# A change to a kernel

A Trainium2 kernel in raw Bass. Each change is traced through the code before it is run; then its result is given, and at the end why.

## The inputs

From the reference program:

~~~python
kernel_name = 'mk_adaln_ffn_d2_seqx_r4_0ea196'
~~~

The reference program's inputs, by name, type and shape:

~~~text
x: float32 [8, 512, 256]
itok_B_0_8: int32 [8]
itok_B_0_7: int32 [8]
L0_cond_W1: float32 [10, 256, 64]
L0_cond_b1: float32 [10, 64]
L0_cond_W2: float32 [10, 64, 256]
L0_cond_b2: float32 [10, 256]
L0_cond_gamma: float32 [10, 256]
L0_cond_beta: float32 [10, 256]
L0_ffn_W1: float32 [1024, 256]
L0_ffn_b1: float32 [1024]
L0_ffn_W2: float32 [256, 1024]
L0_ffn_b2: float32 [256]
L1_cond_weight: float32 [8, 256, 256]
L1_cond_bias: float32 [8, 256]
L1_ffn_w1: float32 [1024, 256]
L1_ffn_conv_w: float32 [1024, 1, 3]
L1_ffn_conv_b: float32 [1024]
L1_ffn_w2: float32 [256, 1024]
~~~

## The kernel

This version passes the check below. Parts that the changes do not touch are left out, as marked.

~~~python
from contextlib import ExitStack
import numpy as np
import concourse.bass as bass
from concourse import mybir
ALU = mybir.AluOpType
ACT = mybir.ActivationFunctionType
AX_X = mybir.AxisListType.X
F32 = mybir.dt.float32
F16 = mybir.dt.float16
BF16 = mybir.dt.bfloat16
I32 = mybir.dt.int32
U16 = mybir.dt.uint16
P = 128
OFFSET = 1536.0
ROUND = float(3 << 22) + 0x6600
QMAX = 127.0
INTEGER = float(3 << 22)
CODE = 128.0
UNIT = 2.0 ** -24
QEPS = 1e-5
LN_EPS = 1e-5
def build_program(nc, t):
    B, S, D = t["x"].shape
    H = t["w1a"].shape[1]
# ... lines 25 to 27 left out
    KD = D // P
    KH = H // P
    TB = S // P
    HS = S // 2
    HH = H // 2
    PAIRS = B * TB // 2
    NW = float(H * D)
    assert TB == 4 and KD == 2 and KH == 8 and S == 512 and A == 64 and B % 2 == 0
    with ExitStack() as ctx:
        def sb(name, shape, dt=F32):
            return ctx.enter_context(nc.sbuf_tensor(name, shape, dt))
        def sem(name):
            return ctx.enter_context(nc.semaphore(name))
        def sems(name, n):
            return [sem(f"{name}{k}") for k in range(n)]
        def wait(eng, s, n):
            if isinstance(n, int) and n <= 0:
                return
            eng.wait_ge(s, n)
        psum = ctx.enter_context(nc.psum_tensor("banks", [P, 8, 512], F32))
        def bank(k, n=1):
            return psum[:, k, :] if n == 1 else psum[:, k:k + n, :]
        def bank16(k, dt):
            return psum[:, k, :].bitcast(dt)
        id32 = sb("id32", [P, P])
# ... lines 53 to 56 left out
        uncode = sb("uncode", [P, P], BF16)
# ... lines 58 to 65 left out
        ws = sb("ws", [P, 4])
# ... lines 67 to 75 left out
        w_up1 = tern[2][:, :].rearrange("p (k h) -> p k h", k=KD)
# ... lines 77 to 87 left out
        dqb = [sb(f"dqb{k}", [P, S]) for k in range(2)]
# ... lines 89 to 138 left out
        s_raw = sems("s_raw", 4)
# ... lines 140 to 143 left out
        s_tern = sems("s_tern", 4)
# ... lines 145 to 150 left out
        s_ldT = sems("s_ldT", 2)
        s_ldcb = sems("s_ldcb", 2)
        s_ldw2 = sems("s_ldw2", 2)
        s_ldx0 = sems("s_ldx0", 2)
        s_ldx = sems("s_ldx", 2)
# ... lines 156 to 166 left out
        s_nmean = sems("s_nmean", PAIR)
        s_ssq = sem("s_ssq")
        s_vare = sem("s_vare")
        s_rstd = sem("s_rstd")
        s_zg = sem("s_zg")
# ... lines 172 to 177 left out
        s_split = sems("s_split", 3)
        s_qc = sem("s_qc")
        s_zT = sem("s_zT")
        s_qT = sem("s_qT")
# ... lines 182 to 188 left out
        s_r1 = sems("s_r1", TB)
        s_q1T = sems("s_q1T", TB)
        s_dn = sem("s_dn")
        s_down = sem("s_down")
        s_x1 = sems("s_x1", PAIR)
# ... lines 194 to 204 left out
        SP2 = S + 2
        amy = sb("amy", [P, TB])
        sy = sb("sy", [P, TB])
# ... lines 208 to 216 stand in the diff
        conv = [raw_all[:, 2 * k:2 * k + 2, :].rearrange("p a (f s) -> p (a f) s", s=S) for k in range(2)]
        r2 = r1
        q2T = [q1T[k][:, :, :].bitcast(U16) for k in range(TB)]
        am2 = [sb(f"am2_{k}", [P, 1]) for k in range(TB)]
# ... lines 221 to 238 left out
        def bank_x(b):
            return 0
# ... lines 241 to 244 left out
        BANK_U = [3, 4, 7]
        KT = KH // 2
        p_ldw = sems("p_ldw", 2)
# ... lines 248 to 252 left out
        p_xT = sems("p_xT", 2)
        p_xTe = sems("p_xTe", 2)
        p_lin = sems("p_lin", 2)
        p_amy = sem("p_amy")
        p_sy = sem("p_sy")
        p_qsy = sem("p_qsy")
# ... lines 259 to 267 stand in the diff
        p_a = sem("p_a")
        p_last = sem("p_last")
        p_mid = sem("p_mid")
        p_first = sem("p_first")
        p_sum = sem("p_sum")
        p_cT = sems("p_cT", TB)
        p_silu = sems("p_silu", TB)
        p_am2 = sem("p_am2")
        p_s2 = sem("p_s2")
        p_qs2 = sems("p_qs2", TB)
        p_r2 = sems("p_r2", TB)
        p_wide = sems("p_wide", 2)
        p_wideT = sems("p_wideT", 2)
        p_wideTe = sems("p_wideTe", 2)
        p_part = sems("p_part", PAIR)
        p_q2T = sems("p_q2T", TB)
        p_dn = sems("p_dn", TB)
        p_o = sems("p_o", PAIR)
        p_st = sems("p_st", 2)
        def item(ap, n):
            return ap[bass.ds(n, 1)].squeeze(0)
        def on(op, b, *k):
            if 0 <= b < B:
                op(b, *k)
# ... lines 292 to 316 left out
        def _(sp):
            sp.dma_start(ids_sb[:, 0:B], t["ids0"]).then_inc(s_ids, 16)
            def load_adapter(b):
# ... lines 320 to 330 left out
                sp.dma_start(cw2[par][A:A + 1, :], t["cb2"][bass.ds(lang, 1), :]).then_inc(s_ldw2[par], 16)
            def load_langs():
                sp.dma_start(langs[:, :], t["ids0"].to_broadcast([L, B])).then_inc(s_langs, 16)
# ... lines 334 to 340 left out
            def transpose1(b, j):
                sp.wait_ge(s_r1[j], b + 1)
                wait(sp, s_dn, tile(b - 1, j))
                sp.dma_start_transpose(q1T[j][:, :, :].bitcast(U16), r1[j][:, :]).then_inc(s_q1T[j], 16)
            def load2(b):
                par = b % 2
                if b == 0:
                    sp.wait_ge(s_ids, 32)
                subj = sp.value_load(ids_sb[0:1, bass.ds(b + B, 1)], min_val=0, max_val=NS - 1)
                wait(sp, p_lin[1], b - 1)
                sp.dma_start(wl1[par][:, :, :], item(wl_all, subj)).then_inc(p_ldw[par], 16)
            def transpose2(b, k):
                sp.wait_ge(p_r2[k], b + 1)
                if b == 0:
                    sp.wait_ge(s_dn, tile(B - 1, k))
                wait(sp, p_dn[k], b)
                sp.dma_start_transpose(q2T[k][:, :, :], r2[k][:, :]).then_inc(p_q2T[k], 16)
# ... lines 358 to 376 stand in the diff
            def store_last(b, k):
                sp.wait_ge(p_part[k // 2], 2 * b + k % 2 + 1)
                sp.dma_start(x_out[b][:, k, :], tokens(b)[:, k, :]).then_inc(p_st[k // 2], 16)
            def slot2(s):
                once(s, B - 4, transpose2, 3, 2)
# ... lines 382 to 390 stand in the diff
                once(s, B - 4, transpose2, 4, 2)
                once(s, B - 2, transpose2, 6, 2)
                once(s, B - 4, transpose2, 4, 3)
# ... lines 394 to 406 left out
            def first():
                load_first_rows(); load_langs(); load_affine(); load_adapter(0); load_weights(0); load_adapter(1)
                load_ids(); load_weights(1); load_adapter(2); load_adapter(3); load_weights(2); load_weights(3)
                load_table(); load_taps(); transpose1(0, 0); transpose1(0, 1); load_adapter(4); load2(0)
                transpose1(0, 2); transpose1(0, 3); load_adapter(5); transpose1(1, 0); load_adapter(6)
                transpose1(1, 1); transpose1(1, 2); transpose1(1, 3); load2(1); transpose1(2, 0); transpose1(2, 1)
# ... lines 413 to 424 stand in the diff
                store_last(7, 1); store_last(7, 2); store_last(7, 3)
            run(first, slot2, ending)
            sp.wait_ge(p_st[0], 16 * (B + 1))
            sp.wait_ge(p_st[1], 16 * (B + 1))
        @block.scalar
        def _(act):
            def load_first_tokens(p):
                act.dma_start(tokens(0)[:, 2 * p:2 * p + 2, :], x_tiles[0][:, 2 * p:2 * p + 2, :]).then_inc(s_ldx0[p], 16)
            def load_identity():
                act.dma_start(id32[:, :], t["ident"]).then_inc(s_ldid, 16)
# ... lines 435 to 440 left out
            def load_bias2():
                act.dma_start(b2f[:, :], t["b2a"].to_broadcast([P, D])).then_inc(s_ldb2, 16)
            act.wait_ge(s_ones, 1)
            act.activation(tiny[:, :], ones[:, 0:1], ACT.Gelu)
            def scaled_weights(n):
                act.wait_ge(s_wsc, 2 * n + 2)
                act.activation(raw[n], raw[n], ACT.Copy, scale=iws[:, n:n + 1], bias=INTEGER).then_inc(s_wround, 1)
            def ternary(n):
                act.wait_ge(s_wclip, n)
                act.activation(tern[n][:, :], raw[n], ACT.Copy, bias=-INTEGER).then_inc(s_tern[n], 1)
            def identities():
                act.wait_ge(s_ldid, 16)
                act.activation(id16[:, :], id32[:, :], ACT.Copy)
                act.activation(idb[:, :], id32[:, :], ACT.Copy).then_inc(s_ident, 1)
# ... lines 455 to 458 left out
            def bias_leading():
                act.wait_ge(s_wsc, 2)
                act.wait_ge(s_ldb1, 48)
                act.activation(bias9b[:, :], b1row[:, :], ACT.Copy, scale=iws[:, 0:1]).then_inc(s_b1, 1)
            def bias_scaled():
                act.wait_ge(s_b1, 1)
                act.activation(b1row[:, :], b1row[:, :], ACT.Copy, scale=iws[:, 0:1]).then_inc(s_b1, 1)
            def bias_middle():
                act.wait_ge(s_b1, 3)
                act.activation(bias9b[64:P, :], b1rest[64:P, :], ACT.Copy).then_inc(s_b1, 1)
# ... lines 469 to 476 left out
            def adapter_hidden(b):
# ... lines 478 to 480 left out
                for h in range(2):
                    rows = slice(h * A, (h + 1) * A)
                    ins = act.activation(hT[0:A, h * HS:(h + 1) * HS], bank(bank_hidden(b))[rows, 0:HS], ACT.Relu,
                                         bias=cb1[b % 2][rows, 0:1])
                ins.then_inc(s_relu, 1)
            def affine_columns():
                act.wait_ge(s_gbc, 1)
                act.activation(affineT[:, :, :], columns, ACT.Copy).then_inc(s_gbT, 1)
            def squares(b, p):
# ... lines 490 to 494 left out
                ins.then_inc(s_ssq, 1)
# ... lines 496 to 501 left out
            def untranspose_z(b, p):
# ... lines 503 to 506 left out
                act.activation(qcT[p][:, :, :].rearrange("p a c -> p (a c)"),
                               bank16(BANK_QT, BF16)[:, 512:768], ACT.Copy).then_inc(s_qT, 1)
            def gelu(b, j):
                p = j // 2
                act.wait_ge(s_up, tile(b, j))
                act.wait_ge(s_dqz, pair(b, p))
                wait(act, *before(s_r1, b, j, 2))
                act.activation(g1[j % 2][:, :], bank(BANK_UP + 2 * (j % 2), 2), ACT.Gelu,
                               scale=dqz[p][:, j % 2:j % 2 + 1]).then_inc(s_gelu, 1)
            def round1(b, j):
                act.wait_ge(s_qs1, tile(b, j))
                wait(act, s_q1T[j], 16 * b)
                act.activation(r1[j][:, :], g1[j % 2][:, :], ACT.Copy, scale=qs1[j % 2][:, 0:1],
                               bias=CODE).then_inc(s_r1[j], 1)
            def dequant_down1(b, k):
                act.wait_ge(s_dn, tile(b, 2 + k))
                act.wait_ge(s_dq1, pair(b, 1))
                wait(act, s_x1[1], b)
                act.activation(down[:, k, :], bank(BANK_DN)[:, k * D:(k + 1) * D], ACT.Copy,
                               scale=dq1[1][:, k:k + 1]).then_inc(s_down, 1)
            def lead(b, k):
                act.wait_ge(p_xT[k], b + 1)
                wait(act, p_lin[k], b)
                act.activation(x2T[:, 2 * k:2 * k + 2, :, :].rearrange("p a k c -> p (a k c)"),
                               bank(bank_x(b)), ACT.Copy).then_inc(p_xTe[k], 1)
            def round_y(b, k):
                wait(act, p_yT, 16 * b)
                act.wait_ge(p_qsy, b + 1)
                for a in range(2):
# ... lines 536 to 546 stand in the diff
                if g == 0:
                    act.wait_ge(s_const, 32)
                    act.wait_ge(p_pad, 1)
                act.activation(bank(BANK_U[g % 3]), apad[:, f, 2:S + 2], ACT.Copy,
                               scale=taps[:, f, 2:3]).then_inc(p_last, 1)
            def silu(b, k):
                act.wait_ge(p_cT[k], b + 1)
                if wide_bits(b, k):
                    act.wait_ge(p_cT[TB - 1], b)
                else:
                    if b == 0 and k < 2:
                        act.wait_ge(s_r1[k + 2], B)
                    wait(act, p_r2[(k + 2) % TB], b + 1 if k >= 2 else b)
                act.activation(silu_out(b, k), bank(bank_c(b, k), 2), ACT.Silu).then_inc(p_silu[k], 1)
            def round2(b, k):
                act.wait_ge(p_qs2[k], b + 1)
                if b == 0:
                    act.wait_ge(s_q1T[k], 16 * B)
                wait(act, p_q2T[k], 16 * b)
                act.activation(r2[k][:, :], silu_out(b, k), ACT.Copy, scale=qs2[k][:, 0:1],
                               bias=CODE).then_inc(p_r2[k], 1)
            def round_wide(k):
                act.wait_ge(p_qs2[k], B)
                act.activation(wide[k][:, 0:HH], silu_out(B - 1, k)[:, 0:HH], ACT.Copy, scale=qs2[k][:, 0:1],
                               bias=ROUND).then_inc(p_wide[0], 1)
            def untranspose_wide(k):
                act.wait_ge(p_wideT[0], k - 1)
                wait(act, p_dn[k], B - 1)
                act.activation(wideT[k][:, 0:KT, :].rearrange("p f c -> p (f c)"),
                               bank16(BANK_W[k, 0], F16)[:, 0:KT * P], ACT.Copy, bias=-OFFSET).then_inc(p_wideTe[0], 1)
            def dequant2(b, k):
                act.wait_ge(p_dn[k], b + 1)
                act.wait_ge(p_dq2, pair(b, k // 2))
                wait(act, p_o[k // 2], b)
                act.activation(down2_out[:, k, :], bank(BANK_D2)[:, (k % 2) * D:(k % 2 + 1) * D], ACT.Copy,
                               scale=dq2[k // 2][:, k % 2:k % 2 + 1]).then_inc(p_part[k // 2], 1)
            def slot2(s):
                on(silu, s - 2, 0)
                on(round2, s - 3, 3)
                on(last_tap, s - 1, 3)
                on(last_tap, s - 1, 4)
                on(silu, s - 2, 1)
# ... lines 589 to 600 stand in the diff
                on(round2, s - 2, 1)
                on(last_tap, s, 0)
                on(silu, s - 2, 3)
                on(last_tap, s, 1)
                on(last_tap, s, 2)
                on(dequant2, s - 2, 0)
                on(lead, s + 1, 1)
            def first():
# ... lines 609 to 622 left out
                squares(5, 1); round_z(4, 1); ternary(3); gelu(3, 2); untranspose_z(4, 0); dequant_down1(2, 0)
                load_tokens(7); gelu(3, 3); squares(6, 0); dequant_down1(2, 1); untranspose_z(4, 1); adapter_hidden(7)
                round_z(5, 0); gelu(4, 0); squares(6, 1); gelu(4, 1); gelu(4, 2); round_z(5, 1); untranspose_z(5, 0)
                dequant_down1(3, 0); squares(7, 0); gelu(4, 3); dequant_down1(3, 1); untranspose_z(5, 1); gelu(5, 0)
                lead(0, 0); gelu(5, 1); round_z(6, 0); lead(0, 1); squares(7, 1); untranspose_z(6, 0); gelu(5, 2)
# ... lines 628 to 640 stand in the diff
                round_wide(2); dequant2(6, 3); untranspose_wide(2); round_wide(3); untranspose_wide(3)
            run(first, slot2, ending)
        @block.gpsimd
        def _(pool):
# ... lines 645 to 648 left out
            pool.memset(uncode[:, :], -CODE * UNIT).then_inc(s_uncode, 1)
# ... lines 650 to 658 left out
            def bias_table():
                pool.wait_ge(s_ldid, 16)
                pool.tensor_tensor(subjects[:, :], id32[:, 32:32 + NS], id32[:, 64:64 + NS], ALU.add).then_inc(s_subj, 1)
                pool.wait_ge(s_subj, 1)
                pool.tensor_tensor(subjects[:, :], subjects[:, :], id32[:, 96:96 + NS], ALU.add).then_inc(s_subj, 1)
# ... lines 664 to 672 left out
            def negative_mean(b, p):
                pool.wait_ge(s_xx, pair(b, p))
                wait(pool, s_ssq, pair(b - 1, p))
                wait(pool, s_zg, pair(b - 1, p))
                pool.tensor_scalar(nmean[p][:, :], sums[p][:, :], -1.0 / D, 0.0, ALU.mult, ALU.add) \
                    .then_inc(s_nmean[p], 1)
            def inverse_deviation(b, p):
                pool.wait_ge(s_ssq, pair(b, p))
# ... lines 681 to 685 left out
            def residual(b, p):
# ... lines 687 to 690 left out
                pool.tensor_tensor(xs[:, n, :, :], xs[:, n, :, :],
                                   b2f[:, :].unsqueeze(1).to_broadcast([P, 2, D]), ALU.add).then_inc(s_xb, 1)
            def split_scales(b, p):
# ... lines 694 to 696 left out
                pool.tensor_copy(parts[0], qsz[p][:, :].unsqueeze(2).to_broadcast([P, 2, 3])).then_inc(s_split[0], 1)
# ... lines 698 to 700 left out
                pool.tensor_copy(parts[1], qsr1[:, :].unsqueeze(2).to_broadcast([P, 2, 3])).then_inc(s_split[2], 1)
                pool.wait_ge(s_split[2], pair(b, p))
                pool.tensor_tensor(parts[2], qsr1[:, :].unsqueeze(2).to_broadcast([P, 2, 3]),
                                   qc[:, :, 1:2, 1].to_broadcast([P, 2, 3]), ALU.subtract).then_inc(s_qc, 1)
            def scale_of_up1(b, p):
# ... lines 706 to 709 left out
                pool.tensor_scalar(dqz[p][:, :], sz[p][:, :], ws[:, 0:1], 0.0, ALU.mult, ALU.add).then_inc(s_dqz, 1)
# ... lines 711 to 725 left out
            def add_down1(b):
# ... lines 727 to 729 left out
                pool.tensor_tensor(xs[:, n, :, :], xs[:, n, :, :], down[:, :, :], ALU.add).then_inc(s_x1[1], 1)
            def column_sums(n):
                w = w_dn0 if n == 1 else w_dn1
                pool.wait_ge(s_tern[n], 1)
                wait(pool, s_colsum, n // 2)
                pool.tensor_tensor(colpart[:, :, :], w[:, 0:4, :], w[:, 4:8, :], ALU.add).then_inc(s_colpart, 1)
                pool.wait_ge(s_colpart, n)
                pool.tensor_tensor(colpart[:, 0:2, :], colpart[:, 0:2, :], colpart[:, 2:4, :], ALU.add) \
                    .then_inc(s_colpart, 1)
# ... lines 739 to 747 stand in the diff
                pool.tensor_scalar(dq2[p][:, :], s2[p][:, :], ws[:, 3:4], 1.0 if wide_bits(b, 2 * p) else 1.0 / UNIT,
                                   ALU.mult, ALU.mult) \
                    .then_inc(p_dq2, 1)
            def middle_tap(b, f):
                pool.wait_ge(p_a, KH * b + f + 1)
                if b == 0:
                    pool.wait_ge(s_const, 32)
                    pool.wait_ge(s_tern[3], 1)
                    pool.wait_ge(s_wsum, 4)
                if f < TURNED:
                    wait(pool, p_sum, TB * b + f // 2 - 1)
                    out = mid[f // 2 % 2][:, f % 2, :]
                else:
                    wait(pool, p_cT[TB - 1], b - 1)
                    out = mid_last[b % 2][:, :]
                pool.tensor_scalar(out, apad[:, f, 1:S + 1], taps[:, f, 1:2],
                                   convb[:, f:f + 1], ALU.mult, ALU.add).then_inc(p_mid, 1)
            def tap_sum(b, q):
                c = conv[b % 2]
                n = min(2, TURNED - 2 * q)
                pool.wait_ge(p_first, KH * b + 2 * q + n)
                pool.wait_ge(p_mid, KH * b + 2 * q + n)
                pool.tensor_tensor(c[:, 2 * q:2 * q + n, :], c[:, 2 * q:2 * q + n, :],
                                   mid[q % 2][:, 0:n, :], ALU.add).then_inc(p_sum, 1)
            def round2(b, k):
                pool.wait_ge(p_qs2[k], b + 1)
                if b == 0:
                    pool.wait_ge(s_q1T[k], 16 * B)
                wait(pool, p_q2T[k], 16 * b)
                pool.tensor_scalar(r2[k][:, :], silu_out(b, k), qs2[k][:, 0:1], CODE, ALU.mult, ALU.add) \
                    .then_inc(p_r2[k], 1)
# ... lines 779 to 848 left out
        def _(dve):
# ... lines 850 to 854 left out
            def weight_scale(n):
# ... lines 856 to 861 left out
                dve.reciprocal(iws[:, n:n + 1], ws[:, n:n + 1]).then_inc(s_wsc, 1)
            def ternary(n):
# ... lines 864 to 867 left out
                dve.scalar_tensor_tensor(out=tern[n][:, :], in0=raw[n], scalar=thr[:, n:n + 1],
                                         in1=lowb, op0=ALU.is_gt, op1=ALU.subtract).then_inc(s_tern[n], 1)
# ... lines 870 to 872 left out
            def add_adapted(b, p):
# ... lines 874 to 878 left out
                wait(dve, s_zg, pair(b - 1, p))
                wait(dve, s_ssq, pair(b - 1, p))
# ... lines 881 to 886 left out
            def centre(b, p):
# ... lines 888 to 893 left out
                ins.then_inc(s_zg, 1)
            def normalise(b, p):
                dve.wait_ge(s_zg, pair(b, p))
# ... lines 897 to 917 left out
            def absmax1(b, j):
                dve.wait_ge(s_gelu, tile(b, j))
                dve.tensor_reduce(am1[j % 2][:, :], g1[j % 2][:, :], AX_X, ALU.max, apply_absolute_value=True) \
                    .then_inc(s_am1, 1)
            def scale1(b, j):
                dve.wait_ge(s_am1, tile(b, j))
                wait(dve, s_dq1, pair(b - 1, j // 2))
                dve.tensor_scalar(s1[j // 2][:, j % 2:j % 2 + 1], am1[j % 2][:, :], QEPS, 1.0 / QMAX, ALU.max, ALU.mult) \
                    .then_inc(s_s1, 1)
            def inverse1(b, j):
                dve.wait_ge(s_s1, tile(b, j))
                wait(dve, *before(s_r1, b, j, 2))
                dve.reciprocal(qs1[j % 2][:, :], s1[j // 2][:, j % 2:j % 2 + 1]).then_inc(s_qs1, 1)
            def final1(b, k):
                dve.wait_ge(s_dn, tile(b, k))
                dve.wait_ge(s_xb, pair(b, 0))
                dve.wait_ge(s_dq1, pair(b, 0))
                dve.scalar_tensor_tensor(out=xs[:, PAIR * b, k, :], in0=bank(BANK_DN)[:, k * D:(k + 1) * D],
                                         scalar=dq1[0][:, k:k + 1], in1=xs[:, PAIR * b, k, :],
                                         op0=ALU.mult, op1=ALU.add).then_inc(s_x1[0], 1)
            def pads():
                dve.wait_ge(s_const, 32)
                dve.memset(apad[:, :, 0:1], 0.0)
                dve.memset(apad[:, :, S + 1:S + 2], 0.0).then_inc(p_pad, 1)
# ... lines 942 to 945 left out
            def scale_y(b):
                wait(dve, p_dqy, b)
# ... lines 948 to 951 left out
            def inverse_y(b):
                dve.wait_ge(p_sy, b + 1)
                wait(dve, p_ry[0], b)
                wait(dve, p_ry[1], b)
# ... lines 956 to 965 stand in the diff
                wait(dve, p_cT[TB - 1], b - 1)
                dve.scalar_tensor_tensor(out=conv[b % 2][:, f, :], in0=apad[:, f, 0:S],
                                         scalar=taps[:, f, 0:1], in1=bank(BANK_U[(KH * b + f) % 3]),
                                         op0=ALU.mult, op1=ALU.add).then_inc(p_first, 1)
# ... lines 970 to 978 left out
            def inverse2(b, k):
                dve.wait_ge(p_s2, TB * b + k + 1)
                wait(dve, p_r2[k], b)
                dve.reciprocal(qs2[k][:, :], s2[k // 2][:, k % 2:k % 2 + 1]).then_inc(p_qs2[k], 1)
            def final2(b, k):
                dve.wait_ge(p_dn[k], b + 1)
                dve.wait_ge(p_dq2, pair(b, k // 2))
                dve.scalar_tensor_tensor(out=tokens(b)[:, k, :], in0=bank(BANK_D2)[:, (k % 2) * D:(k % 2 + 1) * D],
                                         scalar=dq2[k // 2][:, k % 2:k % 2 + 1], in1=tokens(b)[:, k, :],
                                         op0=ALU.mult, op1=ALU.add).then_inc(p_part[k // 2], 1)
            def untranspose_wide(k):
                dve.wait_ge(p_wideT[1], k - 1)
                wait(dve, p_dn[k], B - 1)
                dve.tensor_scalar(wideT[k][:, KT:KH, :].rearrange("p f c -> p (f c)"),
                                  bank16(BANK_W[k, 1], F16)[:, 0:KT * P], OFFSET, None, ALU.subtract).then_inc(p_wideTe[1], 1)
# ... lines 994 to 1026 left out
            def first():
# ... lines 1028 to 1053 left out
                normalise(6, 1); absmax_z(6, 1); absmax1(5, 0); inverse_z(6, 0); final1(4, 0); scale1(5, 0)
                absmax1(5, 1); inverse1(5, 0); centre(7, 0); scale_z(6, 1); scale1(5, 1); inverse_z(6, 1)
                final1(4, 1); normalise(7, 0); inverse1(5, 1); absmax1(5, 2); absmax_z(7, 0); scale1(5, 2)
                scale_z(7, 0); inverse1(5, 2); inverse_z(7, 0); centre(7, 1); normalise(7, 1); absmax_z(7, 1)
                absmax1(5, 3); scale1(5, 3); inverse1(5, 3); scale_z(7, 1); absmax1(6, 0); scale1(6, 0)
# ... lines 1059 to 1065 stand in the diff
                first_tap(0, 5); inverse1(7, 2); absmax_y(2, 0); scale1(7, 3); first_tap(0, 6); first_tap(0, 7)
                absmax_y(2, 1); dequant(1, 0); dequant(1, 1); dequant(1, 2); inverse1(7, 3); scale_y(2)
                first_tap(1, 0); inverse_y(2); first_tap(1, 1); dequant(1, 3); first_tap(1, 2); absmax2(0, 0)
                scale2(0, 0); final1(7, 0); first_tap(1, 3); dequant(1, 4); dequant(1, 5); inverse2(0, 0)
                dequant(1, 6); first_tap(1, 4); absmax2(0, 1); final1(7, 1); scale2(0, 1); absmax2(0, 2)
# ... lines 1071 to 1081 left out
        def _(pe):
# ... lines 1083 to 1138 left out
            def transpose_z(b, p):
                if b == 0:
                    pe.wait_ge(s_ident, 2)
                pe.wait_ge(s_rz, pair(b, p))
                pe.wait_ge(s_qc, pair(b, p))
                wait(pe, s_qT, pair(b, p - 1))
                r16 = rz[:, :, :].bitcast(F16)
                for k in range(2):
                    for c in range(KD):
                        pe.transpose(bank16(BANK_QT, F16)[:, (k * KD + c) * P:(k * KD + c + 1) * P],
                                     r16[:, k, 2 * c * P:2 * (c + 1) * P:2], id16[:, :])
                for k in range(2):
                    ins = pe.transpose(bank16(BANK_QT, BF16)[:, 512 + k * P:512 + (k + 1) * P],
                                       qc[:, k, :, :].rearrange("p i j -> p (i j)"), idb[:, :])
                ins.then_inc(s_zT, 1)
            def up1(b, j):
                p, k = j // 2, j % 2
                if b == 0:
                    pe.wait_ge(s_tern[0], 1)
                    pe.wait_ge(s_b1, 5)
                    if j > 0:
                        pe.wait_ge(s_wsc, 4)
                    if j < 2:
                        pe.wait_ge(s_xx, pair(j, 1))
                pe.wait_ge(s_qT, pair(b, p))
                wait(pe, s_gelu, tile(b, j - 2))
                for m in range(2):
                    o = bank(BANK_UP + 2 * k + m)
                    for c in range(KD):
                        pe.matmul(o, qT[p][:, k, c, :], w_up0[:, c, m * 512:(m + 1) * 512], start=(c == 0), stop=False)
                    ins = pe.matmul(o, qcT[p][:, k, :], bias9b[:, m * 512:(m + 1) * 512], start=False, stop=True)
                ins.then_inc(s_up, 1)
            def down1(b, j):
                k = j % 2
                if b == 0:
                    pe.wait_ge(s_tern[1], 1)
                    pe.wait_ge(s_uncode, 1)
                    pe.wait_ge(s_colsum, 1)
                pe.wait_ge(s_q1T[j], 16 * (b + 1))
                if j == 0:
                    wait(pe, s_down, 2 * b)
                elif j <= 2:
                    pe.wait_ge(s_x1[0], 2 * b + j)
                else:
                    pe.wait_ge(s_down, 2 * b + 1)
                o = bank(BANK_DN)[:, k * D:(k + 1) * D]
                for c in range(KH):
                    pe.matmul(o, q1T[j][:, c, :].bitcast(F16), w_dn0[:, c, :], start=(c == 0), stop=False)
                ins = pe.matmul(o, uncode[:, :], colsum[1][:, :], start=False, stop=True)
                ins.then_inc(s_dn, 1)
            def transpose_x(b, k):
                pe.wait_ge(s_x1[k], 2 * b + 2 if k == 0 else b + 1)
                if k == 0:
# ... lines 1192 to 1198 stand in the diff
                    for j in range(KD):
                        c = (a * KD + j) * P
                        ins = pe.transpose(bank(bank_x(b))[:, c:c + P], tokens(b)[:, 2 * k + a, j * P:(j + 1) * P],
                                           id32[:, :])
                ins.then_inc(p_xT[k], 1)
            def linear(b, k):
                par = b % 2
                pe.wait_ge(p_xTe[k], b + 1)
                pe.wait_ge(p_ldw[par], 16 * (b // 2 + 1))
                if k == 0:
                    if b == 0:
# ... lines 1210 to 1215 stand in the diff
                    pe.wait_ge(s_ids, 32)
                    pe.wait_ge(s_subj, 2)
                    pe.wait_ge(s_table, 4)
                subj = pe.value_load(ids_sb[0:1, bass.ds(b + B, 1)], min_val=0, max_val=NS - 1)
                for a in range(2):
                    for j in range(KD):
                        pe.matmul(bank(bank_y(b, k))[:, a * D:(a + 1) * D], x2T[:, 2 * k + a, j, :],
                                        wl1[par][:, j, :], start=(j == 0), stop=False)
                    ins = pe.matmul(bank(bank_y(b, k))[:, a * D:(a + 1) * D],
# ... lines 1225 to 1240 stand in the diff
                    pe.wait_ge(p_sum, TB * (b + 1))
                    pe.wait_ge(p_first, KH * (b + 1))
                    pe.wait_ge(p_mid, KH * (b + 1))
                    if b == 0:
                        pe.wait_ge(s_gelu, tile(B - 1, TB - 1))
                if b < B - 1:
                    if k == 0:
                        wait(pe, p_silu[TB - 1], b)
                    else:
                        pe.wait_ge(p_silu[k - 1], b + 1)
                elif k == 0:
                    pe.wait_ge(p_silu[TB - 1], b)
                elif k == 1:
                    pe.wait_ge(p_first, KH * B)
# ... lines 1255 to 1266 left out
            def down2(b, k):
# ... lines 1268 to 1282 left out
                else:
                    pe.wait_ge(p_q2T[k], 16 * (b + 1))
                    for f in range(KH):
                        pe.matmul(o, q2T[k][:, f, :].bitcast(F16), w_dn1[:, f, :], start=(f == 0), stop=False)
                    ins = pe.matmul(o, uncode[:, :], colsum[3][:, :], start=False, stop=True)
                ins.then_inc(p_dn[k], 1)
# ... lines 1289 to 1295 stand in the diff
                    pe.wait_ge(p_ry[0], B)
                else:
                    pe.wait_ge(p_silu[2], B)
                bits = wide[k][:, :].bitcast(F16)
# ... lines 1300 to 1304 left out
            def keep_busy2(i):
                for _ in range(2):
                    pe.matmul(bank(2)[:, 0:P], ones[:, :], ones[:, :], start=True, stop=True)
# ... lines 1308 to 1314 stand in the diff
                on(transpose_x, s + 1, 1)
                on(up, s, 2)
                on(down2, s - 2, 0)
                on(linear, s + 1, 0)
                on(transpose_conv, s - 1, 0)
                on(up, s, 3)
                on(up, s, 4)
                on(linear, s + 1, 1)
                on(transpose_conv, s - 1, 1)
                on(up, s, 5)
# ... lines 1325 to 1331 stand in the diff
                adapter_out(1, 1); weight_total(1); keep_busy(4); keep_busy(5); transpose_z(0, 0); adapter_in(2)
                keep_busy(6); affine_rows(1); adapter_out(2, 0); up1(0, 0); up1(0, 1); keep_busy(7); transpose_z(0, 1)
                adapter_out(2, 1); keep_busy(8); up1(0, 2); up1(0, 3); affine_rows(2); weight_total(2); keep_busy(9)
                keep_busy(10); adapter_in(3); keep_busy(11); transpose_z(1, 0); adapter_out(3, 0); down1(0, 0)
                up1(1, 0); transpose_z(1, 1); adapter_out(3, 1); up1(1, 1); weight_total(3); down1(0, 1)
# ... lines 1337 to 1339 left out
                down1(1, 3); adapter_out(5, 1); transpose_z(3, 1); up1(3, 0); up1(3, 1); affine_rows(5); adapter_in(6)
                down1(2, 0); adapter_out(6, 0); transpose_z(4, 0); down1(2, 1); up1(3, 2); adapter_out(6, 1)
                up1(3, 3); down1(2, 2); up1(4, 0); down1(2, 3); transpose_z(4, 1); adapter_in(7); down1(3, 0)
                affine_rows(6); adapter_out(7, 0); up1(4, 1); down1(3, 1); up1(4, 2); transpose_z(5, 0); up1(4, 3)
                down1(3, 2); adapter_out(7, 1); down1(3, 3); up1(5, 0); transpose_z(5, 1); transpose_x(0, 0)
# ... lines 1345 to 1355 stand in the diff
                transpose_x(4, 0)
            def ending():
                transpose_conv(7, 3); keep_busy2(0); down2(6, 2); keep_busy2(1); keep_busy2(2); down2(6, 3)
                keep_busy2(3); transpose_wide(2, 0); down2(7, 0); transpose_wide(2, 1); keep_busy2(4); down2(7, 1)
                keep_busy2(5); transpose_wide(3, 0); down2(7, 2); transpose_wide(3, 1); down2(7, 3)
            run(first, slot2, ending)
def kernel(x, itok_B_0_8, itok_B_0_7, L0_cond_W1, L0_cond_b1, L0_cond_W2, L0_cond_b2, L0_cond_gamma,
# ... lines 1363 to 1369 left out
    B, S, D = x.shape
# ... lines 1371 to 1401 left out
~~~

## The check

Each version is built for the chip and then run in the instruction-level simulator with its race detector on. The run must end, and the outputs must be finite and agree with the reference within bounds. A version can fail by a data race, a semaphore race, a deadlock, NaN or inf, wrong values, a read of memory that it has not written, or a refusal by the build. The simulator fills memory that was never written with NaN and refuses most reads of bytes that still belong to an earlier tile.

## Change 1, to the kernel above

~~~diff
--- before.py
+++ after.py
@@ -208,9 +208,8 @@
         qsy = sb("qsy", [P, TB])
         dqy = sb("dqy", [P, TB])
         ry = sb("ry", [P, TB, D], U16)
-        ryT = sb("ryT", [P, TB, KD, P], U16)
-        yT = [sb(f"yT{k}", [P, TB, KD, P], BF16) for k in range(2)]
-        dqy_rows = nc.dram_tensor("dqy_rows", [B, S], F32, kind="Internal").ap()
+        ryT = [sb(f"ryT{k}", [P, TB, KD, P], U16) for k in range(2)]
+        low_up = sb("low_up", [P, KH])
         mid_last = [sb(f"mid_last{k}", [P, S]) for k in range(2)]
         TURNED = KH - 1
         apad = sb("apad", [P, KH, SP2])
@@ -259,9 +258,10 @@
         p_dqy = sem("p_dqy")
         p_ry = sems("p_ry", 2)
         p_yT = sem("p_yT")
-        p_yTe = sem("p_yTe")
-        p_row = sem("p_row")
-        p_dqb = sems("p_dqb", 2)
+        p_bc = sem("p_bc")
+        p_bce = sem("p_bce")
+        p_low = sem("p_low")
+        p_lowe = sem("p_lowe")
         p_pad = sem("p_pad")
         s_uncode = sem("s_uncode")
         p_up = sem("p_up")
@@ -358,19 +358,9 @@
             def transpose_y(b):
                 sp.wait_ge(p_ry[0], b + 1)
                 sp.wait_ge(p_ry[1], b + 1)
-                wait(sp, p_yTe, b)
-                sp.dma_start_transpose(ryT[:, :, :, :].rearrange("p k j c -> p (k j) c"),
+                wait(sp, p_up, KH * (b - 1))
+                sp.dma_start_transpose(ryT[b % 2][:, :, :, :].rearrange("p k j c -> p (k j) c"),
                                        ry[:, :, :].rearrange("p k d -> p (k d)")).then_inc(p_yT, 16)
-            def store_scales(b):
-                sp.wait_ge(p_dqy, b + 1)
-                sp.dma_start(dqy_rows[b].rearrange("(k p) -> p k", p=P), dqy[:, :], allow_slow_non_contiguous=True).then_inc(p_row, 16)
-            def load_scales(b):
-                sp.wait_ge(p_row, 16 * (b + 1))
-                if b == 0:
-                    sp.wait_ge(s_zg, PAIRS)
-                    sp.wait_ge(s_ssq, PAIRS)
-                wait(sp, p_a, KH * (b - 1))
-                sp.dma_start(dqb[b % 2][:, :], dqy_rows[bass.ds(b, 1), :].to_broadcast([P, S])).then_inc(p_dqb[b % 2], 16)
             def store2(b, p):
                 sp.wait_ge(p_o[p], b + 1)
                 sp.dma_start(x_out[b][:, 2 * p:2 * p + 2, :], tokens(b)[:, 2 * p:2 * p + 2, :]).then_inc(p_st[p], 16)
@@ -382,9 +372,7 @@
                 once(s, B - 4, transpose2, 3, 3)
                 on(store2, s - 5, 1)
                 on(store2, s - 4, 0)
-                on(store_scales, s + 2)
                 on(transpose_y, s + 2)
-                on(load_scales, s + 2)
                 on(transpose2, s, 0)
                 on(transpose2, s, 1)
                 once(s, B - 3, transpose2, 5, 2)
@@ -413,12 +401,12 @@
                 load_adapter(7); transpose1(2, 2); transpose1(2, 3); transpose1(3, 0); transpose1(3, 1)
                 transpose1(3, 2); transpose1(3, 3); transpose1(4, 0); transpose1(4, 1); transpose1(4, 2)
                 transpose1(4, 3); transpose1(5, 0); transpose1(5, 1); transpose1(5, 2); transpose1(5, 3); load2(2)
-                store_scales(0); transpose1(6, 0); transpose1(6, 1); transpose_y(0); load_scales(0); transpose1(6, 2)
-                transpose1(6, 3); transpose1(7, 0); load2(3); store_scales(1); transpose_y(1); load_scales(1)
-                transpose1(7, 1); transpose1(7, 2); load2(4); store_scales(2); transpose_y(2); transpose1(7, 3)
-                load_scales(2); transpose2(0, 0); load2(5); transpose2(0, 1); transpose2(0, 2); store_scales(3)
-                transpose2(0, 3); transpose_y(3); load_scales(3); transpose2(1, 0); transpose2(1, 1); transpose2(1, 2)
-                transpose2(1, 3); store_scales(4); transpose_y(4); load2(6); load_scales(4); transpose2(2, 0)
+                transpose1(6, 0); transpose1(6, 1); transpose_y(0); transpose1(6, 2)
+                transpose1(6, 3); transpose1(7, 0); load2(3); transpose_y(1)
+                transpose1(7, 1); transpose1(7, 2); load2(4); transpose_y(2); transpose1(7, 3)
+                transpose2(0, 0); load2(5); transpose2(0, 1); transpose2(0, 2)
+                transpose2(0, 3); transpose_y(3); transpose2(1, 0); transpose2(1, 1); transpose2(1, 2)
+                transpose2(1, 3); transpose_y(4); load2(6); transpose2(2, 0)
                 transpose2(2, 1); transpose2(2, 2); transpose2(2, 3); load2(7)
             def ending():
                 store2(4, 1); store2(5, 0); store2(5, 1); store2(6, 0); store_last(7, 0); store2(6, 1)
@@ -536,11 +524,13 @@
                     ins = act.activation(ry[:, 2 * k + a, :], bank(bank_y(b, k))[:, a * D:(a + 1) * D], ACT.Copy,
                                          scale=qsy[:, 2 * k + a:2 * k + a + 1], bias=CODE)
                 ins.then_inc(p_ry[k], 1)
-            def lead_q(b):
-                act.wait_ge(p_yT, 16 * (b + 1))
-                wait(act, p_up, KH * (b - 1))
-                act.activation(yT[b % 2][:, :, :, :].rearrange("p k j c -> p (k j c)"),
-                               ryT[:, :, :, :].rearrange("p k j c -> p (k j c)"), ACT.Copy, bias=-CODE).then_inc(p_yTe, 1)
+            def lead_scales(b):
+                act.wait_ge(p_bc, b + 1)
+                if b == 0:
+                    act.wait_ge(s_zg, PAIRS)
+                    act.wait_ge(s_ssq, PAIRS)
+                wait(act, p_a, KH * (b - 1))
+                act.activation(dqb[b % 2][:, :], bank(bank_x(b)), ACT.Copy).then_inc(p_bce, 1)
             def last_tap(b, f):
                 g = KH * b + f
                 act.wait_ge(p_a, g + 1)
@@ -589,12 +579,12 @@
                 on(round_y, s, 0)
                 on(round_y, s, 1)
                 on(dequant2, s - 3, 1)
+                on(lead_scales, s)
                 on(last_tap, s - 1, 5)
                 on(round2, s - 2, 0)
                 on(last_tap, s - 1, 6)
                 on(dequant2, s - 3, 2)
                 on(silu, s - 2, 2)
-                on(lead_q, s)
                 on(last_tap, s - 1, 7)
                 on(lead, s + 1, 0)
                 on(dequant2, s - 3, 3)
@@ -628,13 +618,13 @@
                 round_z(6, 1); dequant_down1(4, 0); gelu(5, 3); untranspose_z(6, 1); dequant_down1(4, 1); gelu(6, 0)
                 round_z(7, 0); gelu(6, 1); round_y(0, 0); round_y(0, 1); gelu(6, 2); untranspose_z(7, 0)
                 round_z(7, 1); dequant_down1(5, 0); gelu(6, 3); gelu(7, 0); dequant_down1(5, 1); untranspose_z(7, 1)
-                lead_q(0); gelu(7, 1); lead(1, 0); gelu(7, 2); last_tap(0, 0); last_tap(0, 1); lead(1, 1)
-                last_tap(0, 2); last_tap(0, 3); round_y(1, 0); last_tap(0, 4); round_y(1, 1); last_tap(0, 5)
-                lead(2, 0); gelu(7, 3); dequant_down1(6, 0); last_tap(0, 6); lead(2, 1); lead_q(1)
+                lead_scales(0); gelu(7, 1); lead(1, 0); gelu(7, 2); last_tap(0, 0); last_tap(0, 1); lead(1, 1)
+                last_tap(0, 2); last_tap(0, 3); round_y(1, 0); last_tap(0, 4); round_y(1, 1); lead_scales(1); last_tap(0, 5)
+                lead(2, 0); gelu(7, 3); dequant_down1(6, 0); last_tap(0, 6); lead(2, 1)
                 dequant_down1(6, 1); last_tap(0, 7); last_tap(1, 0); last_tap(1, 1); last_tap(1, 2); silu(0, 0)
-                round_y(2, 0); round_y(2, 1); last_tap(1, 3); lead(3, 0); silu(0, 1); last_tap(1, 4); round2(0, 0)
+                round_y(2, 0); round_y(2, 1); lead_scales(2); last_tap(1, 3); lead(3, 0); silu(0, 1); last_tap(1, 4); round2(0, 0)
                 silu(0, 2); last_tap(1, 5); last_tap(1, 6); lead(3, 1); round2(0, 1); dequant_down1(7, 0); silu(0, 3)
-                last_tap(1, 7); lead_q(2); dequant_down1(7, 1); last_tap(2, 0); dequant2(0, 0); last_tap(2, 1)
+                last_tap(1, 7); dequant_down1(7, 1); last_tap(2, 0); dequant2(0, 0); last_tap(2, 1)
                 last_tap(2, 2)
             def ending():
                 round2(6, 3); silu(7, 0); silu(7, 1); dequant2(6, 1); silu(7, 2); silu(7, 3); dequant2(6, 2)
@@ -739,9 +729,9 @@
                 pool.wait_ge(s_colpart, n + 1)
                 pool.tensor_tensor(colsum[n][:, :], colpart[:, 0, :], colpart[:, 1, :], ALU.add).then_inc(s_colsum, 1)
             def spread_of_up(b):
-                wait(pool, p_row, 16 * b)
+                wait(pool, p_bc, b)
                 pool.wait_ge(p_sy, b + 1)
-                pool.tensor_scalar(dqy[:, :], sy[:, :], ws[:, 2:3], 0.0, ALU.mult, ALU.add).then_inc(p_dqy, 1)
+                pool.tensor_scalar(dqy[:, :], sy[:, :], ws[:, 2:3], 1.0 / UNIT, ALU.mult, ALU.mult).then_inc(p_dqy, 1)
             def scale_of_down(b, p):
                 wait(pool, p_part[p], 2 * b)
                 pool.wait_ge(p_s2, tile(b, 2 * p + 1))
@@ -956,10 +946,16 @@
                 dve.reciprocal(qsy[:, :], sy[:, :]).then_inc(p_qsy, 1)
             def dequant(b, f):
                 dve.wait_ge(p_up, KH * b + f + 1)
-                dve.wait_ge(p_dqb[b % 2], 16 * (b // 2 + 1))
+                dve.wait_ge(p_bce, b + 1)
+                if b == 0 and f == 0:
+                    dve.wait_ge(p_lowe, 1)
                 wait(dve, p_mid, KH * (b - 1) + f + 1)
-                dve.tensor_tensor(apad[:, f, 1:S + 1], bank(BANK_U[(KH * b + f) % 3]), dqb[b % 2][:, :], ALU.mult) \
-                    .then_inc(p_a, 1)
+                dve.scalar_tensor_tensor(out=apad[:, f, 1:S + 1], in0=bank(BANK_U[(KH * b + f) % 3]),
+                                         scalar=low_up[:, f:f + 1], in1=dqb[b % 2][:, :],
+                                         op0=ALU.add, op1=ALU.mult).then_inc(p_a, 1)
+            def low_copy():
+                dve.wait_ge(p_low, 1)
+                dve.tensor_copy(low_up[:, :], bank(2)[:, 0:KH]).then_inc(p_lowe, 1)
             def first_tap(b, f):
                 dve.wait_ge(p_last, KH * b + f + 1)
                 dve.wait_ge(p_a, KH * b + f + 1)
@@ -1059,7 +1055,7 @@
                 absmax_y(0, 0); inverse_z(7, 1); inverse1(6, 0); absmax_y(0, 1); final1(5, 0); scale_y(0)
                 inverse_y(0); absmax1(6, 1); scale1(6, 1); inverse1(6, 1); final1(5, 1); absmax1(6, 2); scale1(6, 2)
                 inverse1(6, 2); absmax1(6, 3); scale1(6, 3); inverse1(6, 3); absmax1(7, 0); scale1(7, 0)
-                inverse1(7, 0); final1(6, 0); absmax1(7, 1); final1(6, 1); scale1(7, 1); dequant(0, 0); inverse1(7, 1)
+                inverse1(7, 0); final1(6, 0); absmax1(7, 1); final1(6, 1); scale1(7, 1); low_copy(); dequant(0, 0); inverse1(7, 1)
                 dequant(0, 1); first_tap(0, 0); dequant(0, 2); first_tap(0, 1); absmax_y(1, 0); first_tap(0, 2)
                 dequant(0, 3); absmax_y(1, 1); scale_y(1); inverse_y(1); dequant(0, 4); first_tap(0, 3); dequant(0, 5)
                 dequant(0, 6); first_tap(0, 4); absmax1(7, 2); dequant(0, 7); absmax1(7, 3); scale1(7, 2)
@@ -1192,7 +1188,7 @@
                     if b == 0:
                         pe.wait_ge(s_xx, PAIRS)
                     else:
-                        pe.wait_ge(p_ry[1], b)
+                        pe.wait_ge(p_bce, b)
                 else:
                     pe.wait_ge(p_xTe[0], b + 1)
                 for a in range(2):
@@ -1210,6 +1206,7 @@
                         pe.wait_ge(s_z, PAIRS)
                     elif b == 1:
                         pe.wait_ge(s_qT, PAIRS)
+                        pe.wait_ge(p_lowe, 1)
                     else:
                         pe.wait_ge(p_ry[0], b)
                 if b == 0 and k == 0:
@@ -1225,16 +1222,32 @@
                                     subjects[:, bass.ds(subj, 1)].to_broadcast([P, P]), table[:, :],
                                     start=False, stop=True)
                 ins.then_inc(p_lin[k], 1)
+            def spread_scales(b):
+                pe.wait_ge(p_dqy, b + 1)
+                pe.wait_ge(p_ry[1], b + 1)
+                for k in range(TB):
+                    ins = pe.transpose(bank(bank_x(b))[:, k * P:(k + 1) * P],
+                                       dqy[:, k:k + 1].to_broadcast([P, P]), id32[:, :])
+                ins.then_inc(p_bc, 1)
+            def low_columns():
+                pe.wait_ge(s_tern[2], 1)
+                pe.wait_ge(s_uncode, 1)
+                pe.wait_ge(s_qT, PAIRS)
+                for f in range(KH):
+                    for k in range(KD):
+                        ins = pe.matmul(bank(2)[:, f:f + 1], w_up1[:, k, f * P:(f + 1) * P], uncode[:, 0:1],
+                                        start=(k == 0), stop=(k == KD - 1))
+                ins.then_inc(p_low, 1)
             def up(b, f):
                 if b == 0 and f == 0:
                     pe.wait_ge(s_gelu, tile(B - 1, TB - 2))
                     pe.wait_ge(s_tern[2], 1)
-                pe.wait_ge(p_yTe, b + 1)
+                pe.wait_ge(p_yT, 16 * (b + 1))
                 g = KH * b + f
                 wait(pe, p_first, g - 2)
                 for k in range(KD):
                     ins = pe.matmul(bank(BANK_U[g % 3]), w_up1[:, k, f * P:(f + 1) * P],
-                                    yT[b % 2][:, :, k, :], start=(k == 0), stop=(k == KD - 1))
+                                    ryT[b % 2][:, :, k, :].bitcast(F16), start=(k == 0), stop=(k == KD - 1))
                 ins.then_inc(p_up, 1)
             def transpose_conv(b, k):
                 if k == 0:
@@ -1289,7 +1302,7 @@
             def transpose_wide(k, h):
                 pe.wait_ge(p_wide[h], k - 1)
                 if (k, h) == (2, 0):
-                    pe.wait_ge(p_ry[1], B)
+                    pe.wait_ge(p_bce, B)
                 elif (k, h) == (2, 1):
                     pe.wait_ge(p_first, KH * B)
                 elif (k, h) == (3, 0):
@@ -1308,7 +1321,9 @@
             def slot2(s):
                 on(up, s - 1, 7)
                 on(down2, s - 3, 2)
+                on(spread_scales, s)
                 on(down2, s - 3, 3)
+                on(transpose_x, s + 1, 0)
                 on(transpose_conv, s - 2, 3)
                 on(up, s, 0)
                 on(up, s, 1)
@@ -1325,7 +1340,6 @@
                 on(down2, s - 2, 1)
                 on(up, s, 6)
                 on(transpose_conv, s - 1, 2)
-                on(transpose_x, s + 2, 0)
             def first():
                 keep_busy(0); adapter_in(0); affine_columns(); affine_rows(0); adapter_out(0, 0); adapter_out(0, 1)
                 weight_total(0); adapter_in(1); keep_busy(1); keep_busy(2); keep_busy(3); adapter_out(1, 0)
@@ -1345,11 +1359,11 @@
                 up1(5, 1); down1(4, 0); up1(5, 2); affine_rows(7); transpose_x(0, 1); down1(4, 1); transpose_z(6, 0)
                 up1(5, 3); down1(4, 2); up1(6, 0); down1(4, 3); up1(6, 1); transpose_z(6, 1); linear(0, 0)
                 linear(0, 1); down1(5, 0); up1(6, 2); down1(5, 1); transpose_z(7, 0); up1(6, 3); down1(5, 2)
-                up1(7, 0); transpose_x(1, 0); transpose_z(7, 1); down1(5, 3); up1(7, 1); down1(6, 0); up1(7, 2)
-                down1(6, 1); transpose_x(1, 1); up(0, 0); up(0, 1); up(0, 2); linear(1, 0); up(0, 3); linear(1, 1)
-                up(0, 4); up(0, 5); up1(7, 3); down1(6, 2); up(0, 6); transpose_x(2, 0); transpose_x(2, 1); up(0, 7)
+                up1(7, 0); spread_scales(0); transpose_z(7, 1); down1(5, 3); up1(7, 1); down1(6, 0); up1(7, 2)
+                down1(6, 1); transpose_x(1, 0); transpose_x(1, 1); up(0, 0); up(0, 1); up(0, 2); low_columns(); linear(1, 0); up(0, 3); linear(1, 1)
+                up(0, 4); up(0, 5); up1(7, 3); down1(6, 2); up(0, 6); spread_scales(1); transpose_x(2, 0); transpose_x(2, 1); up(0, 7)
                 linear(2, 0); down1(6, 3); linear(2, 1); up(1, 0); up(1, 1); up(1, 2); transpose_conv(0, 0); up(1, 3)
-                down1(7, 0); transpose_conv(0, 1); up(1, 4); up(1, 5); transpose_x(3, 0); down1(7, 1); up(1, 6)
+                down1(7, 0); transpose_conv(0, 1); up(1, 4); up(1, 5); spread_scales(2); transpose_x(3, 0); down1(7, 1); up(1, 6)
                 transpose_x(3, 1); transpose_conv(0, 2); linear(3, 0); up(1, 7); down1(7, 2); transpose_conv(0, 3)
                 linear(3, 1); down1(7, 3); up(2, 0); up(2, 1); down2(0, 0); up(2, 2); transpose_conv(1, 0); up(2, 3)
                 down2(0, 1); up(2, 4); transpose_conv(1, 1); up(2, 5); transpose_conv(1, 2); up(2, 6)
~~~

### Trace

1. The diff, in order.
- Buffers: ryT becomes two buffers, low_up [P, 8] is new, and yT and the DRAM dqy_rows go.
- Semaphores: p_bc, p_bce, p_low and p_lowe replace p_yTe, p_row and p_dqb.
- SP: transpose_y writes ryT[b % 2] after p_up. store_scales and load_scales go, also from the slot and the lists.
- ACT: lead_q becomes lead_scales, which copies bank 0 into dqb[b % 2]. Its place in the slot and the lists moves.
- Pool: spread_of_up waits p_bc and folds in 1/UNIT.
- DVE: dequant becomes a scalar_tensor_tensor with low_up. low_copy reads bank 2 and is listed before dequant(0, 0).
- PE: transpose_x(b, 0) waits p_bce instead of p_ry[1]; linear(1, 0) gains p_lowe; spread_scales and low_columns are new; up reads ryT bitcast to F16 after p_yT; transpose_wide(2, 0) waits p_bce.
- PE order: the slot gains spread_scales(s) and transpose_x(s + 1, 0) and loses transpose_x(s + 2, 0). Lists in first() are edited.

2. Is the arithmetic the same? ry holds q + 128 in U16, and the F16 view of it is (q + 128) * 2^-24. up gives the sum of w * (q + 128) * UNIT. low_columns gives the sum of w * (-128 * UNIT), as uncode is -CODE * UNIT. Their sum is UNIT * sum(w * q), and dqy carries ws / UNIT. The output row of low_columns is h within f, as in up, so low_up[:, f:f+1] fits. Values agree.

3. Does spread_scales lay the scales out correctly? A transpose is in.T @ identity. With dqy[:, k:k+1] broadcast to [P, P], each output row holds the 128 token scales of tile k, and four tiles fill 512 columns, which is one bank of fp32. The layout is p within k, as in the removed DRAM view.

4. Can ryT be overwritten while up reads it? transpose_y(b) waits `p_up, KH * (b - 1)`. For b = 2 that is 8, all of up(0); for b = 7 it is 48, all of up(5). The buffer of b - 2 is free then. ry itself is kept by round_y's `wait(act, p_yT, 16 * b)`, which also prevents two transposes from sharing p_yT counts in flight. Closed.

5. Can dqb be overwritten early? lead_scales(b) waits `p_a, KH * (b - 1)`: for b = 2 that is 8, the dequants of b = 0. For b = 0 the s_zg and s_ssq waits moved over from load_scales. dequant(b) waits p_bce >= b + 1. Closed.

6. Bank 2 for low_columns: it waits `s_qT, PAIRS` (16), low_copy waits p_low, and linear(1, 0) waits `p_lowe, 1`. In a start=(k == 0) pair the two matmuls of one f are adjacent, so clearing bits for the next f loses no data. low_up is written before dequant(0, 0) reads it, with `p_lowe` awaited. bank_y is left out, but the waits in linear match a use of bank 2 from b = 1.

7. Does first() hang early? PE: spread_scales(0) waits p_ry[1] >= 1, met by round_y(0, 1). ACT lead_scales(0) then raises p_bce to 1, and transpose_x(1, 0) passes. up(0, 0) waits s_gelu for tile (7, 2). gelu(7, 2) follows lead(1, 0), whose transpose_x(1, 0) now precedes up(0, 0). up(0, 2) needs p_first 0, so low_columns is reached before DVE stops at low_copy. No cycle here.

8. spread_scales(1) stands after up(0, 6), which needs p_first 4. first_tap(0, 3) needs last_tap(0, 3), which stands ahead of lead_scales(1) on ACT. p_bce reaches 2, then transpose_x(2, 0) passes. spread_scales(2) stands after up(1, 5), which needs p_first 11. That is first_tap(1, 2), fed by last_tap(1, 2), ahead of lead_scales(2). p_bce reaches 3 and transpose_x(3, 0) passes. The pool's order is left out; nothing printed contradicts p_dqy arriving.

9. Where does first() hand over to the slots on PE? The last printed line of the edited list is `down2(0, 1); up(2, 4); transpose_conv(1, 1); up(2, 5); transpose_conv(1, 2); up(2, 6)`. The slot opens with `on(up, s - 1, 7)`, so the first slot must be s = 3, giving up(2, 7). ACT agrees: its first() ends at last_tap(2, 2), and slot 3 runs last_tap(2, 3).

10. In the old slot the last item was `on(transpose_x, s + 2, 0)`. For s = 2, which first() plays, that is transpose_x(4, 0). The kernel listing shows `transpose_x(4, 0)` on its own line after lines 1345 to 1355, just before `def ending()`. Does the diff remove it? The last hunk is -1345,11: seven context lines and four removed lines, covering 1345 to 1355. Line 1356 is outside it, so transpose_x(4, 0) still closes first().

11. What does that call wait for now? With b = 4 and k = 0 it runs `pe.wait_ge(p_bce, b)`, p_bce >= 4. p_bce gets 1 per lead_scales. The fourth is lead_scales(3), which waits `p_bc, b + 1` = 4. p_bc gets its fourth increment from spread_scales(3). The edited list of first() holds spread_scales(0), (1) and (2) only; spread_scales(3) comes from `on(spread_scales, s)` in slot 3, behind transpose_x(4, 0) on the same PE queue.

12. Can another increment satisfy it? p_bce is raised only in lead_scales and p_bc only in spread_scales. PE instructions of one stream run in order, and the wait blocks the stream. PE waits for ACT's lead_scales(3), and ACT waits for a PE instruction behind the blocked one. The old wait, p_ry[1] >= 4, had no such dependence on a later PE item. Slot 3 would also issue transpose_x(4, 0) a second time, raising p_xT[0] once too often, but that point is never reached.

13. The remaining place, transpose_wide(2, 0) waiting p_bce >= B, comes in the ending and would be satisfied by lead_scales(7).

14. Ranking: values, buffer reuse and bank 2 hold as far as printed. The PE wait for p_bce 4 at the end of first() cannot be met on any schedule, since its producer, lead_scales(3) on ACT, waits for spread_scales(3), which sits behind it on the same PE queue. The forecast is a deadlock after p_bce has reached 3.

Verdict before the run: it deadlocks (chance of passing: 4 in 100).

### Result

The version deadlocked.

~~~text
DeadlockException: Deadlock detected!
simulate(): machine quiescent with 13 timeline(s) still parked — deadlock:
  Core 0: ACT waits for PE, PE waits for ACT.
  Core 0: ACT is stuck at I-1290 (EventSemaphore, just before kernel.py:533): p_bc (Sem204) is 3 and must be >= 4. PE I-5796 (Matmult, kernel.py:1229) would add 1, but comes 21 instructions after I-5772, where PE is stuck; 4 more instructions would add to it.
  Core 0: PE is stuck at I-5772 (Matmult, kernel.py:1197): p_bce (Sem205) is 3 and must be >= 4. ACT I-1291 (Activation, kernel.py:533) would add 1, but comes 1 instruction after I-1290, where ACT is stuck; 4 more instructions would add to it.
  Core 0: DVE is stuck at I-3693 (EventSemaphore, just before kernel.py:963): p_last (Sem212) is 21 and must be >= 22. ACT I-1293 (Activation, kernel.py:540) would add 1, but comes 2 instructions after I-1290, where ACT is stuck; 42 more instructions would add to it.
  Core 0: SP is stuck at I-503 (EventSemaphore, just before kernel.py:357): p_r20 (Sem230) is 1 and must be >= 2. PL I-2676 (TensorScalarPtr, kernel.py:767) would add 1, but comes 183 instructions after I-2396, where PL is stuck; 6 more instructions would add to it.
  Core 0: PL is stuck at I-2396 
~~~

## Trying a fix

Steps 10 to 12 found it: PE I-5772 is the leftover `transpose_x(4, 0)` closing `first()`, wanting p_bce 4 at 3, while ACT I-1290, `lead_scales(3)`, wants p_bc 4 from `spread_scales(3)`, 21 instructions behind. Slot 3 already issues that call, so the leftover must go.

~~~diff
--- before.py
+++ after.py
@@ -1368,5 +1368,4 @@
                 linear(3, 1); down1(7, 3); up(2, 0); up(2, 1); down2(0, 0); up(2, 2); transpose_conv(1, 0); up(2, 3)
                 down2(0, 1); up(2, 4); transpose_conv(1, 1); up(2, 5); transpose_conv(1, 2); up(2, 6)
-                transpose_x(4, 0)
             def ending():
                 transpose_conv(7, 3); keep_busy2(0); down2(6, 2); keep_busy2(1); keep_busy2(2); down2(6, 3)
~~~

PE now goes from `up(2, 6)` to slot 3, where `spread_scales(3)` precedes the only `transpose_x(4, 0)`, so p_bc and p_bce reach 4 and p_xT[0] rises once per batch. The remaining risk is the left-out Pool order: `spread_of_up(3)` must not sit behind work that needs `last_tap(2, 5)`, which ACT issues after `lead_scales(3)`. The lists for earlier batches make that unlikely; a fault in the ending is also possible. Chance of passing: 80 in 100.

The patched version passed the check.

The run confirms that the wait cycle is gone and that no second fault shows, though the patched version was not run on a chip. The patch cures the fault: one surplus line goes and no order is added. The change stays whole. The forecast's worry about Pool's left-out order did not come true.

## Why change 1 failed

The rule comes from the code and the message: a wait cannot be met when every increment that could still meet it depends, directly or through another queue, on an instruction behind that wait on its own queue. Before the change the call waited for p_ry[1], raised by `round_y(3, 1)`, whose PE input `linear(3, 1)` stood earlier in `first()`. A chip would hang too; the Trainium skill's page on debugging hangs lists unsatisfiable semaphore waits.

The trace in hindsight. Steps 10 to 12 decided it: the hunk arithmetic showed that the call survives, and the count of `spread_scales` calls closed the cycle. Step 8's thresholds recount correctly: p_first 4 for `up(0, 6)` and 11 for `up(1, 5)`. Its open point, Pool's order, and step 6's guess about bank_y rested on left-out lines. p_bce reaching 3 settles that p_dqy arrived for the first three batches, and the passing run of the patched version settles the rest for the simulator. The second fault named in step 12, the double issue in slot 3, was not run to, and the patched version does not have it.

To carry over. When a software-pipelined slot moves an operation to another iteration offset or gives it a new wait, recheck the prologue and the ending: each call that a batch needs must be issued once, and any instruction of its own queue on which its wait depends must stand ahead of it.
